# A change to a kernel

A Trainium2 kernel in Tile for eight cores. Each change is traced through the code before it is run; then its result is given, and at the end why.

## The inputs

From the reference program:

~~~python
kernel_name = 'mk_adj_preln_d2_adj_512_aa432c'
def setup_float32(seed: int = 0):
    np.random.seed(seed)
    _w = jnp.asarray
    def _rec_inputs():
        import jax
        import jax.numpy as jnp
        _gk = jax.random.key(0)
        x = -0.0003929 + 0.9999 * jax.random.normal(jax.random.fold_in(_gk, 1), (32, 512, 512), jnp.float32)
        _w = (1.0 + jnp.arange(512, dtype=jnp.float32)) ** -0.5
        _w = _w / _w.mean()
        _pij = jnp.clip(0.03125 * _w[:, None] * _w[None, :], 0.0, 1.0)
        _a = jax.random.uniform(jax.random.fold_in(_gk, 2), (32, 512, 512)) < _pij
        _a = jnp.logical_or(_a, jnp.eye(512, dtype=bool))
        _af = _a.astype(jnp.float32)
        _af = _af * jax.random.uniform(jax.random.fold_in(_gk, 3), (32, 512, 512), jnp.float32, 0.05, 1)
        adj = _af
        _nm = jnp.ones((32, 512), dtype=bool)
        nodemask = jnp.where(_nm, 1.0, 0.0).astype(jnp.float32)
        return x, adj, nodemask
    x, adj, nodemask = _rec_inputs()
    def _L0_gnn_setup():
        import jax, jax.numpy as jnp
        import numpy as np
        EPS = 1e-06
        key = jax.random.key(0)
        k1, k2, k3 = jax.random.split(key, 3)
        B, N, F, O = (8, 4096, 512, 512)
        x = jax.random.normal(k1, (B, N, F), dtype=jnp.float32)
        adj = jax.random.uniform(k2, (B, N, N), dtype=jnp.float32)
        W = jax.random.normal(k3, (O, 2 * F), dtype=jnp.float32) * (1.0 / np.sqrt(2 * F))
        return {'x': x, 'adj': adj, 'W': W}
    _L0_gnn_all = _L0_gnn_setup()
    _L0_gnn_in = {k: v for k, v in _L0_gnn_all.items() if k in ('W', )}
    del _L0_gnn_all
    def _L1_gnn_setup():
        import jax, jax.numpy as jnp
        import numpy as np
        B, N, IN_DIM, ATT_DIM = (2, 8192, 512, 512)
        key = jax.random.key(0)
        k1, k2, k3, k4 = jax.random.split(key, 4)
        X = jax.random.normal(k1, (B, N, IN_DIM), dtype=jnp.float32)
        adj = jax.random.uniform(k2, (B, N, N), dtype=jnp.float32)
        mask = jnp.ones((B, N), dtype=jnp.float32)
        Wqk = jax.random.normal(k3, (IN_DIM, 2 * ATT_DIM), dtype=jnp.float32) / np.sqrt(IN_DIM)
        Wv = jax.random.normal(k4, (IN_DIM, IN_DIM), dtype=jnp.float32) / np.sqrt(IN_DIM)
        return {'X': X, 'adj': adj, 'mask': mask, 'Wqk': Wqk, 'Wv': Wv}
    _L1_gnn_all = _L1_gnn_setup()
    _L1_gnn_in = {k: v for k, v in _L1_gnn_all.items() if k in ('Wqk', 'Wv', )}
    del _L1_gnn_all
    return {
        "x": x,
        "adj": adj,
        "nodemask": nodemask,
        "L0_gnn_W": _L0_gnn_in["W"],
        "L1_gnn_Wqk": _L1_gnn_in["Wqk"],
        "L1_gnn_Wv": _L1_gnn_in["Wv"],
    }
def setup_inputs():
    return {k: jnp.asarray(v).astype(jnp.bfloat16) for k, v in setup_float32(0).items()}
~~~

## The kernel

This version passes the check below.

~~~python
from concourse import bass, bass_isa, mybir
from concourse.masks import make_identity
from concourse.libnrt import PhysicalAddress, get_dma_mask_from_physical
from concourse.replica_groups import logical_to_physical_core_id
BF = mybir.dt.bfloat16
F32 = mybir.dt.float32
ACTF = mybir.ActivationFunctionType
ALU = mybir.AluOpType
NB = 4
C = 4
P = 128
N = 512
KB = 1024
ALL = ("core_a", "core_b", "hbm")
def input_shard_spec():
    return {
        "x": (ALL, None, None),
        "adj": (ALL, None, None),
        "nodemask": (ALL, None),
    }
def _sender_masks(arm):
    base = arm.logical - arm.logical % 8
    root = logical_to_physical_core_id(base)
    masks = [get_dma_mask_from_physical(logical_to_physical_core_id(base + r), root) for r in range(8)]
    return PhysicalAddress.from_phys(root), masks
def kernel(tc, ins, outs):
    from contextlib import ExitStack
    with ExitStack() as ctx:
        _kernel(ctx, tc, ins, outs[0])
def _kernel(ctx, tc, ins, out):
    nc = tc.nc
    x, adj, nodemask = ins["x"], ins["adj"], ins["nodemask"]
    w0, wqk, wv = ins["L0_gnn_W"], ins["L1_gnn_Wqk"], ins["L1_gnn_Wv"]
    inv_scale = float(N) ** -0.5
    const = ctx.enter_context(tc.sbuf_pool(name="const", bufs=1))
    keep = ctx.enter_context(tc.sbuf_pool(name="keep", bufs=1))
    big = ctx.enter_context(tc.sbuf_pool(name="big", bufs=1))
    sm = ctx.enter_context(tc.sbuf_pool(name="sm", bufs=2))
    psum = ctx.enter_context(tc.psum_pool(name="ps", bufs=8))
    pid = nc.sync.partition_id()
    is0 = pid == 0
    is0a = nc.scalar.partition_id() == 0
    Z = 56 * KB
    def early(shape, name, kb):
        return big.tile(shape, BF, name=name, offset=Z + kb * KB)
    w0t = early([P, 2 * C, N], "w0t", 0)
    wqt = early([P, C, N], "wqt", 8)
    wks = early([64, N], "wks", 12)
    wkt = early([P, C, 64], "wkt", 13)
    xs = [early([P, C, N], f"x{b}", 16 + 4 * b) for b in range(NB)]
    ats = [keep.tile([P, C, N], BF, name=f"at{b}") for b in range(NB)]
    x1s = [keep.tile([P, C, N], BF, name=f"x1_{b}") for b in range(NB)]
    h1s = [keep.tile([P, C, N], BF, name=f"h1_{b}") for b in range(NB)]
    h1ts = [keep.tile([P, C * C, P], BF, name=f"h1t{b}") for b in range(NB)]
    wvs = const.tile([P, C, N], BF, name="wvs")
    m = const.tile([P, 8, C * 64], BF, name="m")
    m_own = const.tile([P, C * 64], BF, name="m_own")
    maskr = const.tile([NB * C, P], BF, name="maskr")
    maskc = const.tile([P, NB * C], F32, name="maskc")
    smask = const.tile([P, NB * C], F32, name="smask")
    epsc = const.tile([P, 1], F32, name="epsc")
    nc.vector.memset(epsc[:], 1e-5)
    def dma_t(out_ap, in_ap):
        return nc.sync.dma_start_transpose(out=out_ap, in_=in_ap)
    def rows_of(t, b):
        return t[b].rearrange("(c p) f -> p c f", p=P)
    def load_x(b):
        return nc.sync.dma_start(out=xs[b][:], in_=rows_of(x, b))
    def load_adj(b):
        return nc.sync.dma_start(out=h1s[b][:], in_=rows_of(adj, b))
    for c, queue in enumerate([nc.sync, nc.scalar, nc.sync, nc.scalar]):
        queue.dma_start(out=xs[0][:, c, :], in_=rows_of(x, 0)[:, c, :])
    nc.scalar.dma_start(out=maskr[:], in_=nodemask[:, :].rearrange("b (c p) -> (b c) p", p=P))
    nc.scalar.preload_act_table_set("natural_log_exp_and_others")
    for d in (C, C + 2):
        dma_t(w0t[:, d : d + 2, :], w0[:, d * P : (d + 2) * P])
    dma_t(w0t[:, :C, :], w0[:, :N])
    load_x(1)
    load_adj(1)
    dma_t(ats[0][:], adj[0])
    load_x(2)
    load_adj(2)
    identb = const.tile([P, P], BF, name="identb")
    make_identity(nc, identb[:])
    ones = const.tile([P, 1], BF, name="ones")
    nc.vector.memset(ones[:], 1.0)
    onesf = const.tile([P, P], F32, name="onesf")
    nc.vector.memset(onesf[:], 1.0)
    warm = early([P, N], "warm", 14)
    nc.vector.memset(warm[:], 0.0)
    pw = psum.tile([P, N], F32, name="pw", tag="mm")
    for _ in range(8):
        nc.tensor.matmul(pw[:], warm[:, :P], warm[:], start=True, stop=True)
    def in_order(insts):
        for a, b in zip(insts, insts[1:]):
            tc.add_manual_dep(
                b.ins, a.ins.name,
                mybir.DependencyInfo(mybir.DependencyClass.NoSync, mybir.DependencyReason.DATA), reason="in_order",
            )
    def row_stats(src, mv, chunks, after=None, name=None):
        for c in chunks:
            st = sm.tile([P, 6], F32, name="st", bufs=4)
            bn = nc.vector.bn_stats(out=st[:], in_=src[:, c, :])
            if name:
                note(name, bn)
            if c == 0 and after is not None:
                in_order([after, bn])
            nc.vector.bn_aggr(out=mv[:, c, :], in_=st[:])
    def center_relu(src, mv, dst, c):
        return nc.vector.tensor_scalar(
            out=dst[:, c, :], in0=src[:, c, :], scalar1=mv[:, c, 0:1], scalar2=0.0, op0=ALU.subtract, op1=ALU.max
        )
    def inv_std(mv, rs):
        ln = nc.scalar.activation(rs, mv[:, :, 1], ACTF.Ln, bias=epsc[:])
        return ln, nc.scalar.activation(rs, rs, ACTF.Exp, scale=-0.5)
    steps = {}
    def note(name, inst):
        steps.setdefault(name, []).append(inst)
        return inst
    hts, rdegs, rs0s, rs1s = {}, {}, {}, {}
    def inv_deg(b, deg):
        rdeg = rdegs[b] = sm.tile([P, C], F32, name="rdeg", bufs=4)
        note(f"inv{b}", nc.vector.tensor_scalar(out=deg[:], in0=deg[:], scalar1=1e-6, scalar2=None, op0=ALU.max))
        note(f"inv{b}", nc.vector.reciprocal(rdeg[:], deg[:]))
    def first_g():
        h = early([P, C, N], "h0", 32)
        ht = hts[0] = early([P, C * C, P], "ht0", 40)
        g = gs[0] = early([P, C, N], "g0", 48)
        mv = sm.tile([P, C, 2], F32, name="mv", bufs=4)
        rs = rs0s[0] = const.tile([P, C], F32, name="rs0")
        stats, aggrs, relus, copies = [], [], [], []
        for k in range(C):
            st = sm.tile([P, 6], F32, name="st", bufs=4)
            stats.append(nc.vector.bn_stats(out=st[:], in_=xs[0][:, k, :]))
            aggrs.append(nc.vector.bn_aggr(out=mv[:, k, :], in_=st[:]))
            relus.append(center_relu(xs[0], mv, h, k))
            pt = psum.tile([P, N], BF, name="pt0", tag="mm")
            for f in range(C):
                nc.tensor.transpose(pt[:, f * P : (f + 1) * P], h[:, k, f * P : (f + 1) * P], identb[:])
            copies.append(
                nc.scalar.copy(ht[:, k * C : (k + 1) * C, :], pt[:].rearrange("p (a b) -> p a b", a=C))
            )
            if k:
                g_chunk_mm(ht, k - 1)
        g_chunk_mm(ht, C - 1)
        ln, _ = inv_std(mv[:], rs[:])
        in_order(copies + [ln])
        order = stats[:1]
        for k in range(C):
            order += [aggrs[k]] + stats[k + 1 : k + 2] + [relus[k]]
        in_order(order)
        outs0 = [g_chunk_out(g, i, rs) for i in range(C)]
        steps["g0"] = outs0
        return relus[-1]
    def prep0(b, dve_after=None):
        h = early([P, C, N], f"h{b}", 32 + 4 * (b % 2))
        ht = hts[b] = early([P, C * C, P], f"ht{b}", 40 + 4 * (b % 2))
        mv = sm.tile([P, C, 2], F32, name="mv", bufs=4)
        rs = sm.tile([P, C], F32, name="rs", bufs=4)
        deg = sm.tile([P, C], F32, name="deg", bufs=4)
        row_stats(xs[b], mv, range(C), dve_after)
        steps[f"std{b}"] = list(inv_std(mv[:], rs[:]))
        for c in range(C):
            a = h1s[b][:, c, :]
            note(f"deg{b}", nc.scalar.activation(a, a, ACTF.Copy, accum_out=deg[:, c : c + 1]))
        inv_deg(b, deg)
        note(f"inv{b}", nc.vector.tensor_mul(rs[:], rs[:], deg[:]))
        if b == 1:
            for c in range(C):
                center_relu(xs[b], mv, h, c)
                last = nc.vector.tensor_scalar_mul(h[:, c, :], h[:, c, :], rs[:, c : c + 1])
        else:
            nb = sm.tile([P, C], F32, name="nb", bufs=4)
            negated = nc.vector.scalar_tensor_tensor(
                out=nb[:], in0=mv[:, :, 0], scalar=-1.0, in1=rs[:], op0=ALU.mult, op1=ALU.mult
            )
            note(f"inv{b}", negated)
            for c in range(C):
                last = nc.scalar.activation(
                    h[:, c, :], xs[b][:, c, :], ACTF.Relu, bias=nb[:, c : c + 1], scale=rs[:, c : c + 1]
                )
                note(f"h{b}", last)
        half = C // 2
        first = dma_t(ht[:, : half * C, :], h[:, :half, :].rearrange("p c f -> p (c f)"))
        in_order([first, dma_t(ht[:, half * C :, :], h[:, half:, :].rearrange("p c f -> p (c f)"))])
        return last, first
    gs, pgs = {}, {}
    def g_chunk_mm(ht, i):
        pg = pgs[i] = psum.tile([P, N], F32, name="pg", tag="mm")
        for f in range(C):
            nc.tensor.matmul(pg[:], ht[:, i * C + f, :], w0t[:, C + f, :], start=f == 0, stop=f == C - 1)
    def g_chunk_out(g, i, scale):
        return nc.scalar.activation(g[:, i, :], pgs[i][:], ACTF.Copy, scale=scale[:, i : i + 1])
    def layer0_g(b):
        g = gs[b] = early([P, C, N], f"g{b}", 48 + 4 * (b % 2))
        for i in range(C):
            g_chunk_mm(hts[b], i)
            note(f"g{b}", g_chunk_out(g, i, rdegs[b]))
    def layer0_first():
        at, ht, g = ats[0], hts[0], gs[0]
        x1 = x1s[0]
        for i in range(C):
            po = psum.tile([P, N], F32, name="po", tag="mm")
            for f in range(C):
                nc.tensor.matmul(po[:], ht[:, i * C + f, :], w0t[:, f, :], start=f == 0, stop=f == C - 1)
            note("y0", nc.scalar.activation(x1[:, i, :], po[:], ACTF.Copy, scale=rs0s[0][:, i : i + 1]))
        pd = psum.tile([P, C], F32, name="pd", tag="mm")
        for i in range(C):
            for j in range(C):
                nc.tensor.matmul(
                    pd[:, i : i + 1], at[:, j, i * P : (i + 1) * P], ones[:], start=j == 0, stop=j == C - 1
                )
        deg = sm.tile([P, C], F32, name="deg", bufs=4)
        note("inv0", nc.vector.tensor_copy(deg[:], pd[:]))
        inv_deg(0, deg)
        for i in range(C):
            pa = psum.tile([P, N], F32, name="pa", tag="mm")
            for j in range(C):
                nc.tensor.matmul(
                    pa[:], at[:, j, i * P : (i + 1) * P], g[:, j, :], start=j == 0, stop=j == C - 1
                )
            y = sm.tile([P, N], BF, name="y")
            total = nc.vector.scalar_tensor_tensor(
                out=y[:], in0=pa[:], scalar=rdegs[0][:, i : i + 1], in1=x1[:, i, :], op0=ALU.mult, op1=ALU.add
            )
            note("sum0", total)
            note("sum0", nc.vector.tensor_scalar(out=x1[:, i, :], in0=y[:], scalar1=0.0, scalar2=None, op0=ALU.max))
            nc.gpsimd.tensor_add(x1[:, i, :], x1[:, i, :], xs[0][:, i, :])
    def layer0(b):
        at, ht, g = ats[b], hts[b], gs[b]
        for i in range(C):
            po = psum.tile([P, N], F32, name="po", tag="mm")
            for f in range(C):
                nc.tensor.matmul(po[:], ht[:, i * C + f, :], w0t[:, f, :], start=f == 0, stop=False)
            for j in range(C):
                nc.tensor.matmul(po[:], at[:, j, i * P : (i + 1) * P], g[:, j, :], start=False, stop=j == C - 1)
            y = sm.tile([P, N], BF, name="y")
            note(f"y{b}", nc.scalar.activation(y[:], po[:], ACTF.Relu, scale=rdegs[b][:, i : i + 1]))
            nc.vector.tensor_add(x1s[b][:, i, :], y[:], xs[b][:, i, :])
    def prep1(b, after=None):
        h1 = h1s[b]
        mv = sm.tile([P, C, 2], F32, name="mv", bufs=4)
        rs = rs1s[b] = const.tile([P, C], F32, name=f"rs1_{b}")
        mr = sm.tile([P, C], F32, name="mr", bufs=4)
        row_stats(x1s[b], mv, range(C), after, name=f"stats1_{b}")
        for c in range(C):
            note(f"center1_{b}", center_relu(x1s[b], mv, h1, c))
        inv_std(mv[:], rs[:])
        nc.vector.tensor_mul(mr[:], maskc[:, b * C : (b + 1) * C], rs[:])
        if b == NB - 1:
            return mr
        dma_t(h1ts[b][:], h1[:].rearrange("p c f -> p (c f)"))
        if b == NB - 2:
            share_m()
        for c in range(C):
            nc.gpsimd.tensor_scalar_mul(h1[:, c, :], h1[:, c, :], mr[:, c : c + 1])
    def prep1_last(mr):
        h1, h1t = h1s[NB - 1], h1ts[NB - 1]
        for c in range(C):
            pt = psum.tile([P, N], BF, name="pt0", tag="mm")
            for f in range(C):
                nc.tensor.transpose(pt[:, f * P : (f + 1) * P], h1[:, c, f * P : (f + 1) * P], identb[:])
            nc.scalar.copy(h1t[:, c * C : (c + 1) * C, :], pt[:].rearrange("p (a b) -> p a b", a=C))
            nc.vector.tensor_scalar_mul(h1[:, c, :], h1[:, c, :], mr[:, c : c + 1])
    def setup_wk():
        pk = psum.tile([P, C, 64], BF, name="pk", tag="mm")
        for d in range(C):
            nc.tensor.transpose(pk[:, d, :], wks[:, d * P : (d + 1) * P], identb[0:64, 0:64])
        nc.scalar.copy(wkt[:], pk[:])
    def setup_m():
        pq = psum.tile([P, C, 64], F32, name="pq", tag="mm")
        for f in range(C):
            for d in range(C):
                nc.tensor.matmul(
                    pq[:, f, :], wqt[:, d, f * P : (f + 1) * P], wkt[:, d, :], start=d == 0, stop=d == C - 1
                )
        nc.scalar.copy(m_own[:], pq[:].rearrange("p a b -> p (a b)"))
    def share_m():
        fence = const.tile([P, NB - 1], BF, name="fence")
        for b in range(NB - 1):
            last = nc.gpsimd.tensor_copy(fence[:, b : b + 1], h1ts[b][:, C * C - 1, P - 1 : P])
        groups = [list(range(8))]
        tc.hold_ready_signals(groups, last.ins)
        with tc.collective(replica_groups=groups, shared_outs=[m[:]], sems=1) as cc:
            (sem,) = cc.sems
            inc = cc.remote_dma_broadcast_einops(m[:], m_own[:], remote_sem=sem, repeat="R p f -> S p R f")
            cc.wait_inc(sem, 16, acquire=[m[:]])
    def setup_mask():
        pm = psum.tile([P, NB * C], BF, name="pm", tag="mm")
        nc.tensor.transpose(pm[:], maskr[:], identb[0 : NB * C, 0 : NB * C])
        nc.vector.tensor_copy(maskc[:], pm[:])
        nc.vector.tensor_scalar_mul(smask[:], maskc[:], inv_scale)
    sems_used = [0]
    def slots(ranks):
        return slice(ranks[0] - 1, ranks[-1], ranks.step)
    def send(cc, b, i, cols):
        o = os[b]
        if b < NB - 2:
            groups = [range(1, 8)]
        elif b == NB - 2:
            groups = [range(1, 4), range(4, 8)]
        else:
            groups = [range(1, 3), range(4, 6), range(3, 8, 4), range(6, 7)]
        sems = cc.sems[sems_used[0] : sems_used[0] + len(groups)]
        sem_first = sems_used[0] == 0
        sems_used[0] += len(groups)
        for arm in tc.SwitchCoreId([mybir.EngineType.Pool], n=128):
            root, masks = _sender_masks(arm)
            r = arm.logical % 8
            if r:
                sem = next(s for s, ranks in zip(sems, groups) if r in ranks)
                cc.remote_dma(
                    recv[b][:, r - 1, i, cols], o[:, i, cols], remote_sem=sem, pid=root.pnc, routing_id=root.rid,
                    dma_engine_mask=masks[r],
                )
            else:
                if sem_first:
                    cc.wait_entry_barrier(synchronizes=[])
                for sem, ranks in zip(sems, groups):
                    count = sum(masks[k].bit_count() for k in ranks)
                    cc.wait_inc(sem, count, acquire=[recv[b][:, slots(ranks), i, cols]])
        rows = slice(i * P, (i + 1) * P)
        nc.scalar.dma_start(out=out[b, rows, cols], in_=o[:, i, cols], cond=is0a)
        for ranks in groups:
            batches = slice(NB * ranks[0] + b, NB * ranks[-1] + b + 1, NB * ranks.step)
            nc.sync.dma_start(
                out=out[batches, rows, cols].rearrange("r p f -> p r f"),
                in_=recv[b][:, slots(ranks), i, cols],
                cond=is0,
            )
    os = {}
    def layer1(b, cc, held):
        x1, at, h1, h1t = x1s[b], ats[b], h1s[b], h1ts[b]
        nm = sm.tile([P, C], F32, name="sm_rs")
        nc.vector.tensor_mul(nm[:], smask[:, b * C : (b + 1) * C], rs1s[b][:])
        w = sm.tile([P, C], F32, name="w")
        for i in range(C):
            rows = slice(i * P, (i + 1) * P)
            pt = psum.tile([P, N], F32, name="pt1", tag="mm")
            for f in range(C):
                nc.tensor.matmul(
                    pt[:].rearrange("p (a b) -> p a b", a=8), h1t[:, i * C + f, :], m[:, :, f * 64 : (f + 1) * 64],
                    start=f == 0, stop=f == C - 1,
                )
            ts = sm.tile([P, N], F32, name="ts", tag="y0")
            nc.scalar.copy(ts[:], pt[:])
            pa = psum.tile([P, N], F32, name="pa1", tag="mm")
            for j in range(C):
                nc.tensor.matmul(pa[:], at[:, j, rows], h1[:, j, :], start=j == 0, stop=j == C - 1)
            junk = sm.tile([P, N], BF, name="junk", bufs=1)
            dot = nc.vector.scalar_tensor_tensor(
                out=junk[:], in0=ts[:], scalar=nm[:, i : i + 1], in1=pa[:], op0=ALU.mult, op1=ALU.mult,
                accum_out=w[:, i : i + 1],
            )
            note(f"dot{b}", dot)
        p = sm.tile([P, C], F32, name="p")
        o = os[b] = keep.tile([P, C, N], BF, name="o", bufs=2)
        chain = []
        class VPart:
            def __init__(self, i, cols=slice(0, N)):
                self.i, self.cols, self.width = i, cols, cols.stop - cols.start
            def matmuls(self, fs):
                if fs[0] == 0:
                    self.pv = psum.tile([P, N], F32, name="pv", tag="mm")
                i = self.i
                return [
                    nc.tensor.matmul(
                        self.pv[:, : self.width], h1t[:, i * C + f, :], wvs[:, f, self.cols],
                        start=f == 0, stop=f == C - 1,
                    )
                    for f in fs
                ]
            def finish(self, p):
                i, cols = self.i, self.cols
                inst = nc.vector.scalar_tensor_tensor(
                    out=o[:, i, cols], in0=self.pv[:, : self.width], scalar=p[:, i : i + 1], in1=x1[:, i, cols],
                    op0=ALU.mult, op1=ALU.add,
                )
                send(cc, b, i, cols)
                return note(f"out{b}", inst)
        every = range(C)
        parts = [VPart(i) for i in range(C)]
        rest = []
        if b < NB - 1:
            parts[C - 1] = VPart(C - 1, slice(0, N // 2))
            rest = [VPart(C - 1, slice(N // 2, N))]
        early_parts = (3, 2, 2, 2)[b]
        for part in (held or []) + parts[:early_parts]:
            chain += part.matmuls(every)
        e = sm.tile([P, C], F32, name="e")
        z = sm.tile([P, 2], F32, name="z")
        order = [steps[f"dot{b}"][-1]]
        tops = sm.tile([P, C], F32, name="tops")
        nc.gpsimd.partition_all_reduce(tops[:], w[:], P, bass_isa.ReduceOp.max)
        for part in held or []:
            order.append(part.finish(part.p))
        top = sm.tile([P, 1], F32, name="top")
        junk = sm.tile([P, C], F32, name="junkc")
        order.append(
            nc.vector.tensor_scalar(
                out=junk[:], in0=tops[:], scalar1=-1.0, scalar2=None, op0=ALU.mult, op1=ALU.min, accum_out=top[:]
            )
        )
        nc.scalar.activation(e[:], w[:], ACTF.Exp, bias=top[:], accum_out=z[:, 0:1])
        pz = psum.tile([P, 1], F32, name="pz", tag="mm")
        chain.append(nc.tensor.matmul(pz[:], onesf[:], z[:, 0:1], start=True, stop=True))
        for part in parts[early_parts:]:
            chain += part.matmuls(every)
        in_order(chain)
        order.append(nc.vector.reciprocal(z[:, 1:2], pz[:]))
        order.append(
            nc.vector.scalar_tensor_tensor(
                out=p[:], in0=e[:], scalar=z[:, 1:2], in1=rs1s[b][:], op0=ALU.mult, op1=ALU.mult
            )
        )
        in_order(order)
        for part in parts:
            part.finish(p)
        for part in rest:
            part.p = p
        return rest
    relu0_done = first_g()
    setup_mask()
    h1_done, h1_sent = prep0(1, dve_after=relu0_done)
    after_prep1 = tc.cur_priority
    chain = [h1_sent, dma_t(ats[1][:], adj[1]), load_x(3), load_adj(3), dma_t(ats[2][:], adj[2])]
    layer0_first()
    after_first = tc.cur_priority
    layer0_g(1)
    with tc.high_priority(offset=tc.cur_priority - after_prep1):
        _, h2_sent = prep0(2, dve_after=h1_done)
    layer0(1)
    chain += [
        h2_sent,
        dma_t(wqt[:], wqk[:, :N]),
        nc.sync.dma_start(out=wks[:], in_=wqk[bass.ds(pid * 64, 64), N:]),
        dma_t(ats[3][:], adj[3]),
        nc.sync.dma_start(out=wvs[:], in_=wv[:, :].rearrange("(c p) d -> p c d", p=P)),
    ]
    in_order(chain)
    layer0_g(2)
    prep1(0)
    with tc.high_priority(offset=tc.cur_priority - after_first):
        prep0(3)
    layer0(2)
    setup_wk()
    layer0_g(3)
    setup_m()
    prep1(1)
    prep1(2)
    layer0(3)
    g1, g2, h2, h3, y1, y2 = (steps[k] for k in ("g1", "g2", "h2", "h3", "y1", "y2"))
    in_order(
        steps["g0"] + steps["deg1"] + steps["std1"] + steps["y0"] + steps["deg2"] + steps["std2"] + [h2[0], g1[0], h2[1], g1[1], g1[2], g1[3], h2[2], h2[3]]
        + y1[:1] + steps["deg3"][:2] + y1[1:2] + steps["deg3"][2:] + steps["std3"] + y1[2:]
        + [h3[0], g2[0], h3[1], g2[1], g2[2], g2[3], h3[2], h3[3]] + y2
    )
    in_order([h1_done] + steps["inv0"] + steps["inv2"] + steps["sum0"] + steps["stats1_0"])
    recv = [big.tile([P, 7, C, N], BF, name=f"recv{b}", offset=28 * KB * b) for b in range(NB)]
    with tc.collective(
        replica_groups=[list(range(8))], shared_outs=[t[:] for t in recv], sems=36
    ) as cc:
        held = None
        for b in range(NB):
            held = layer1(b, cc, held)
            if b == 0:
                mr3 = prep1(3, steps["out0"][-1])
            if b == 1:
                dot, st = steps["dot1"], steps["stats1_3"]
                centers, outs1 = steps["center1_3"], steps["out1"]
                in_order(
                    [dot[0], st[0], st[1], dot[1], st[2], st[3], dot[2]] + centers[:2] + [dot[3]]
                )
                in_order([outs1[0], centers[2], centers[3], outs1[1]])
                prep1_last(mr3)
~~~

## The check

Each version is built for the chip and then run in the instruction-level simulator with its race detector on. The run must end, and the outputs must be finite and agree with the reference within bounds. A version can fail by a data race, a semaphore race, a deadlock, NaN or inf, wrong values, a read of memory that it has not written, or a refusal by the build. The simulator fills memory that was never written with NaN and refuses most reads of bytes that still belong to an earlier tile. Tile gives a tile its slot at its first write; tiles of one tag take their slots in the order in which the code first writes them, while other ready work may be reordered; a deadlock over slots is found when the kernel is built.

## Change 1, to the kernel above

~~~diff
--- before.py
+++ after.py
@@ -295,9 +295,10 @@
         return slice(ranks[0] - 1, ranks[-1], ranks.step)
     def send(cc, b, i, cols):
         o = os[b]
-        if b < NB - 2:
+        first = i == 0 and cols.start == 0
+        if b < NB - 2 and not (b == 0 and first):
             groups = [range(1, 8)]
-        elif b == NB - 2:
+        elif b == 0 or b == NB - 2 and not first:
             groups = [range(1, 4), range(4, 8)]
         else:
             groups = [range(1, 3), range(4, 6), range(3, 8, 4), range(6, 7)]
@@ -381,12 +382,16 @@
         every = range(C)
         parts = [VPart(i) for i in range(C)]
         rest = []
+        halves = slice(0, N // 2), slice(N // 2, N)
         if b < NB - 1:
-            parts[C - 1] = VPart(C - 1, slice(0, N // 2))
-            rest = [VPart(C - 1, slice(N // 2, N))]
-        early_parts = (3, 2, 2, 2)[b]
-        for part in (held or []) + parts[:early_parts]:
-            chain += part.matmuls(every)
+            parts[C - 1] = VPart(C - 1, halves[0])
+            rest = [VPart(C - 1, halves[1])]
+        else:
+            parts[:1] = [VPart(0, cols) for cols in halves]
+        steps_v = [(part, [f]) for part in (held or []) + parts for f in every]
+        early = (12, 10, 10, 15)[b]
+        for part, fs in steps_v[:early]:
+            chain += part.matmuls(fs)
         e = sm.tile([P, C], F32, name="e")
         z = sm.tile([P, 2], F32, name="z")
         order = [steps[f"dot{b}"][-1]]
@@ -404,8 +409,8 @@
         nc.scalar.activation(e[:], w[:], ACTF.Exp, bias=top[:], accum_out=z[:, 0:1])
         pz = psum.tile([P, 1], F32, name="pz", tag="mm")
         chain.append(nc.tensor.matmul(pz[:], onesf[:], z[:, 0:1], start=True, stop=True))
-        for part in parts[early_parts:]:
-            chain += part.matmuls(every)
+        for part, fs in steps_v[early:]:
+            chain += part.matmuls(fs)
         in_order(chain)
         order.append(nc.vector.reciprocal(z[:, 1:2], pz[:]))
         order.append(
@@ -458,7 +463,7 @@
     in_order([h1_done] + steps["inv0"] + steps["inv2"] + steps["sum0"] + steps["stats1_0"])
     recv = [big.tile([P, 7, C, N], BF, name=f"recv{b}", offset=28 * KB * b) for b in range(NB)]
     with tc.collective(
-        replica_groups=[list(range(8))], shared_outs=[t[:] for t in recv], sems=36
+        replica_groups=[list(range(8))], shared_outs=[t[:] for t in recv], sems=43
     ) as cc:
         held = None
         for b in range(NB):
~~~

### Trace

1. Hunks in diff order.
 - `send`: adds `first`; changes which group list is taken for batches 0 and 2. Touches semaphore slices, `recv[b]` slots and the `out` batch slices.
 - `layer1`, parts: adds `halves`; for b=3 chunk 0 becomes two `VPart`s of 256 columns. The flat list `steps_v` and the count `early = (12, 10, 10, 15)[b]` cut the PE chain by single matmuls. Touches tag "mm" of `psum` (8 one-bank slots), `wvs` columns and `o`.
 - `layer1`, after `pz`: the remaining single steps go behind the `pz` matmul.
 - `sems=36` becomes 43.

2. Semaphore count. Old total: b=0 and b=1 have 5 sends of 1 group each, b=2 has 5 of 2, and b=3 has 4 of 4: 5+5+10+16 = 36. New, by condition:
 - b=0, i=0, start 0: `b < NB - 2 and not (b == 0 and first)` is false and `b == 0` holds, so 2 groups. The other four sends take 1 each, giving 6.
 - b=1: the first condition holds for all five, giving 5.
 - b=2: `b == 0 or b == NB - 2 and not first` parses as `b==0 or (b==2 and not first)`. The first send takes the 4-group list and the other four take 2, giving 12.
 - b=3: five parts of 4 groups, giving 20.
 The sum is 6+5+12+20 = 43, the new constant. The slice `cc.sems[sems_used[0] : ...]` never runs short, so `next(...)` finds a semaphore for each rank. 43 is well under the 256 semaphores per NeuronCore; the builder's own reservation is not printed.

3. Can a wait be met by a foreign increment? Each send takes a new slice, so each semaphore serves one chunk and one group. For b=0 chunk 0, ranks 1 to 3 increment semaphore 0 and ranks 4 to 7 semaphore 1. The root waits for `sum(masks[k].bit_count() for k in ranks)` on each. Both lists partition 1..7: {1,2,3},{4..7} and {1,2},{4,5},{3,7},{6}. Sender and root run the same Python for `groups`, so both agree. The entry barrier stays under `sem_first`, true only for b=0 chunk 0, and precedes both of that send's waits. Semaphores are distinct per in-flight group, which also meets the Trainium skill's DMA warning (page "DMA: Bandwidth & Descriptors") about two DMAs in flight sharing one.

4. Do the slots and batches match under the new lists?
 - `range(3, 8, 4)` has last element 7: slots `slice(2, 7, 4)` are 2 and 6; for b=2 the batches `slice(14, 31, 16)` are 14 and 30, which are 4·3+2 and 4·7+2.
 - `range(6, 7)`: slot 5, batch `slice(26, 27, 4)` = 26.
 - For b=0, `range(4, 8)`: slots 3..6, batches `slice(16, 29, 4)` = 16, 20, 24, 28.
 The `acquire=` in the root arm names the same slots and columns that the sync DMA reads, so that read comes after the wait. No batch is written twice or missed.

5. New names. `early = ...` inside `layer1` makes `early` local there and shadows the helper `early(shape, name, kb)`. Does `layer1` call the helper? Its tiles come from `sm.tile`, `psum.tile` and `keep.tile`; none uses `early(`. The other functions have their own scope. `steps_v` does not hide `steps`, so `steps[f"dot{b}"]` still resolves. `halves` is defined for every b before either branch.

6. Part lists by hand.
 - b=0: no held part; parts 0, 1, 2, 3a; 16 steps. `early` 12 is parts 0 to 2 whole, the old cut; 3a follows `pz`.
 - b=1: held (3b of batch 0), then 0, 1, 2, 3a; 20 steps. `early` 10 is held whole, 0 whole, and f=0,1 of part 1. After `pz`: f=2,3 of part 1, then 2 and 3a. b=2 is the same.
 - b=3: held, 0a, 0b, 1, 2, 3; 24 steps. `early` 15 is held, 0a, 0b and f=0,1,2 of part 1. After `pz`: f=3 of part 1, then 2 and 3.
 Every part receives f = 0..3 once and in order. `if fs[0] == 0` creates `self.pv` at the first call and later single-f calls reuse it. `start=f == 0, stop=f == C - 1` gives exactly one start and one stop.

7. Does `pz`, issued inside part 1's open group, clear its partial sum? `pz` has `start=True`, and per the Trainium skill's PSUM page a first matmul clears written-bits over its whole bank for the quadrants written. `pz` is its own live "mm" tile, and part 1's `pv` is still live because its last matmul and `finish` come later. PSUM tiles are padded to a bank, so they occupy different banks. The partial sum keeps its bits, and f=2,3 (or f=3) add to it.

8. Is any reader coded before a write it needs? Held `finish` is called before the late steps, but held's four matmuls are steps 0..3 of every early cut. The other `finish` calls come after the second loop, so they depend on all four matmuls of their tile, including those behind `pz`.

9. Slot deadlock at b=3, the deepest case. First writes are eight tiles pt1/pa1 alternating, then held, 0a, 0b, 1, `pz`, 2, 3: seven tail tiles. The eight are freed by `nc.scalar.copy(ts[:], pt[:])` and the dots, neither of which needs a tail tile. Four early tiles plus `pz` is five, and with 2 and 3 it is seven, under 8. No tail tile has to be freed before another is written. First-write order equals code order: part 1 is written before `pz` and only finished after it.
 - The loop dot → all-reduce → `top` → `e`/`z` → `pz` → `p` → finishes: does anything in it wait on a late matmul? The DVE `order` holds the last dot, held finish, top, reciprocal and p. Held finish needs only early matmuls and the previous layer's `p`. Closed.
 - For b=1 there are six tail tiles, one partly filled across `pz`; its last matmuls need only `h1t` and `wvs`, and the `pt0` tiles of `prep1_last` come later in code.

10. Cross-layer order lists. `steps["out0"][-1]` after `layer1(0)` is still part 3a. At b=1, `outs1` holds 0, 1, 2, 3a, so the `in_order` with `centers` is the same. The split changes only "out3", which no list uses.

11. b=3 halves. `self.pv[:, :256]`, `wvs[:, f, 0:256]` and `wvs[:, f, 256:512]`, and `x1[:, 0, cols]` agree in shape; the engines and operand kinds match those of a full part. The two sends write disjoint columns of `recv[3][:, r-1, 0, :]` and of `out`, on separate semaphores. No tile grows in SBUF.

12. Pool waits. The root's Pool engine blocks in each arm until its senders arrive. Senders do not wait on the root after entry, and `partition_all_reduce` for a layer is coded before that layer's sends and the held send. Splitting a group only splits one wait into several, all satisfied by sends the other cores make.

13. The riskiest new access is `pz` issued inside part 1's open accumulation. It is closed by separate live "mm" tiles in separate banks and by at most seven tail tiles against 8 slots. The semaphore arithmetic lands exactly on 43. No fault was found; what remains is an unprinted builder limit on collective semaphores. The forecast is a pass.

Verdict before the run: it passes the check (chance of passing: 91 in 100).

### Result

The version passed the check.

## Why change 1 passed

A near version deadlocked:

~~~text
concourse.bass_interp.DeadlockException: Deadlock detected!
Core 0, ins I-868, InstMatmult from kernel.py::368 deadlocked waiting for instruction I-881, InstMatmult from kernel.py::410 to start in instruction I-868
Core 0, ins I-869, InstMatmult from kernel.py::368 deadlocked waiting for instruction I-868, InstMatmult from kernel.py::368 to start in instruction I-869
Core 0, ins I-870, InstMatmult from kernel.py::368 deadlocked waiting for instruction I-869, InstMatmult from kernel.py::368 to start in instruction I-870
Core 0, ins I-881, InstMatmult from kernel.py::410 deadlocked waiting for instruction I-868, InstMatmult from kernel.py::368 to start in instruction I-881
[cut]
~~~

From that version to this one:

~~~diff
--- before.py
+++ after.py
@@ -389,7 +389,8 @@
         else:
             parts[:1] = [VPart(0, cols) for cols in halves]
-        for part in (held or []) + parts:
-            chain += part.matmuls(every)
+        steps_v = [(part, [f]) for part in (held or []) + parts for f in every]
         early = (12, 10, 10, 15)[b]
+        for part, fs in steps_v[:early]:
+            chain += part.matmuls(fs)
         e = sm.tile([P, C], F32, name="e")
         z = sm.tile([P, 2], F32, name="z")
@@ -408,5 +409,7 @@
         nc.scalar.activation(e[:], w[:], ACTF.Exp, bias=top[:], accum_out=z[:, 0:1])
         pz = psum.tile([P, 1], F32, name="pz", tag="mm")
-        chain.insert(early, nc.tensor.matmul(pz[:], onesf[:], z[:, 0:1], start=True, stop=True))
+        chain.append(nc.tensor.matmul(pz[:], onesf[:], z[:, 0:1], start=True, stop=True))
+        for part, fs in steps_v[early:]:
+            chain += part.matmuls(fs)
         in_order(chain)
         order.append(nc.vector.reciprocal(z[:, 1:2], pz[:]))
~~~

The likeliest break is the position of `pz` on TensorE. `in_order(chain)` makes each entry follow the one before it, so list order has to agree with the order in which the code writes the tiles. All the V tiles and `pz` share tag "mm", and the section on the check says tiles of one tag are first written in code order.

In the near version the loop wrote every V matmul first and then used `chain.insert(early, nc.tensor.matmul(pz[:], ...))`. The matmul at list index `early` was thus told to follow `pz`, while the code had written it first. The message shows both halves: I-868 waits for I-881 to start, and I-881 waits for I-868 to start. I-869 and I-870 hang behind I-868. Line 410 of the near version is the `chain.insert(...)` line, so I-881 is `pz`; I-868 is likely the first `VPart` matmul after the cut. The message does not say which rule gives the I-881 half; tag order is the likely one.

The passing code emits `steps_v[:early]`, then `chain.append(...)` for `pz`, then `steps_v[early:]`. List order is now code order, so no edge points backward.

At the cuts of 10 and 15, part 1 stays open across `pz`; its `pv` is a separate live tile, and PSUM tiles are padded to a bank, so `start=True` on `pz` cannot clear its written-bits.

On a chip. No chip run of this version is shown, and a pass in the simulator leaves that open.

The trace in hindsight. Step 9 decided it: "First-write order equals code order" is the rule that the near version's list contradicted, though step 13 ranked the open accumulation group of step 7 as riskier.

Step 12 is false: "The root's Pool engine blocks in each arm". `cc.wait_inc` here executes nothing and holds no engine; later accesses to the `acquire=` slices wait.

Step 8 is false for b=0: "steps 0..3 of every early cut". There `held` is None and steps 0..3 are part 0; the held matmuls lead the cut only for b=1, 2 and 3.

Step 3 gives the wrong reason for the shared counts. The DMAs of several ranks in one group are in flight on one semaphore; this is safe because the announced count is the group's full total, not because each DMA has its own semaphore.

The recounts of 36, 43 and seven tail tiles hold. The doubt of steps 2 and 13 about an unprinted semaphore limit is settled for the build: 43 was accepted.

To carry over. When a manual order list covers matmuls that write tiles of one pool tag, check that each entry is also emitted in that position; inserting a later-written instruction earlier in the list can close a cycle with the order in which the code writes the tiles.
